# First full raw-Bass kernel: layer norm, polar-orthogonalised chunk-parallel RMS recurrence, complex-magnitude FFN and residual, with hand-placed semaphores on five engines

A Trainium2 kernel in raw Bass, reviewed for correctness before it was run.

## The reference

~~~python
import numpy as np
import jax
import jax.numpy as jnp
def _softmax(x, axis=-1):
    return jax.nn.softmax(x, axis=axis)
def _gelu(x):
    return jax.nn.gelu(x, approximate=True)
def _silu(x):
    return jax.nn.silu(x)
def _sigmoid(x):
    return jax.nn.sigmoid(x)
def _layernorm(x, axis=-1, eps=1e-05):
    m = jnp.mean(x, axis=axis, keepdims=True)
    v = jnp.var(x, axis=axis, keepdims=True)
    return (x - m) / jnp.sqrt(v + eps)
def _scatter_add(tgt, idx, src, axis=0):
    return tgt.at[idx].add(src)
def _segment_sum(src, seg, n):
    return jax.ops.segment_sum(src, seg, n)
kernel_name = 'mk_prb_d1_jaxref_r8_68d156'
def setup_inputs(seed: int=0):
    np.random.seed(seed)
    _w = jnp.asarray
    def _L0_attn_setup():
        import jax, jax.numpy as jnp
        import numpy as np
        EPS = 1e-06
        def rms(z):
            return z / jnp.sqrt(jnp.mean(z * z, axis=-1, keepdims=True) + EPS)
        def polar_orthogonal(W, iters=12):
            X = W / (jnp.linalg.norm(W) + 1e-08)
            def body(X, _):
                Xn = 1.5 * X - 0.5 * (X @ X.T @ X)
                return (Xn, None)
            X, _ = jax.lax.scan(body, X, None, length=iters)
            return X
        def _reference_tuple_inner(x, Wq, Wv, Wc, identity, W_lh, W_rh):
            B, T, C = x.shape
            O_lh = polar_orthogonal(W_lh)
            O_rh = polar_orthogonal(W_rh)
            q = jnp.einsum('btc,dc->btd', x, Wq)
            v = jnp.einsum('btc,dc->btd', x, Wv)
            def step(h, q_t):
                h_new = rms(h @ O_lh.T + q_t @ O_rh.T)
                return (h_new, h_new)
            h0 = jnp.broadcast_to(identity, (B, C))
            _, qs = jax.lax.scan(step, h0, jnp.swapaxes(q, 0, 1))
            qs = jnp.swapaxes(qs, 0, 1)
            Y = jnp.einsum('btc,dc->btd', qs * v, Wc)
            return (Y, qs)
        key = jax.random.key(seed)
        ks = jax.random.split(key, 8)
        B, T, C = (4, 512, 128)
        s = 1.0 / np.sqrt(C)
        x = jax.random.normal(ks[0], (B, T, C), dtype=jnp.float32)
        Wq = jax.random.normal(ks[1], (C, C), dtype=jnp.float32) * s
        Wv = jax.random.normal(ks[2], (C, C), dtype=jnp.float32) * s
        Wc = jax.random.normal(ks[3], (C, C), dtype=jnp.float32) * s
        identity = jax.random.uniform(ks[4], (C,), dtype=jnp.float32)
        W_lh = jax.random.normal(ks[5], (C, C), dtype=jnp.float32) * s
        W_rh = jax.random.normal(ks[6], (C, C), dtype=jnp.float32) * s
        return {'x': x, 'Wq': Wq, 'Wv': Wv, 'Wc': Wc, 'identity': identity, 'W_lh': W_lh, 'W_rh': W_rh}
    _L0_attn_in = _L0_attn_setup()
    def _L0_ffn_setup():
        import jax, jax.numpy as jnp
        import numpy as np
        INPUT_SIZE = 128
        OUTPUT_SIZE = 128
        key = jax.random.key(seed)
        kx, kt, kp, ktn, kpn = jax.random.split(key, 5)
        x = jax.random.normal(kx, (8, 256, INPUT_SIZE), dtype=jnp.float32)
        theta = jax.random.normal(kt, (INPUT_SIZE, OUTPUT_SIZE), dtype=jnp.float32) * 0.02
        phi = jax.random.normal(kp, (INPUT_SIZE, OUTPUT_SIZE), dtype=jnp.float32) * 0.02
        theta_noise = jax.random.normal(ktn, (INPUT_SIZE, OUTPUT_SIZE), dtype=jnp.float32) * 0.01
        phi_noise = jax.random.normal(kpn, (INPUT_SIZE, OUTPUT_SIZE), dtype=jnp.float32) * 0.01
        return {'x': x, 'theta': theta, 'phi': phi, 'theta_noise': theta_noise, 'phi_noise': phi_noise}
    _L0_ffn_in = _L0_ffn_setup()
    _d = {'L0_attn_x': _L0_attn_in['x'], 'L0_attn_Wq': _L0_attn_in['Wq'], 'L0_attn_Wv': _L0_attn_in['Wv'], 'L0_attn_Wc': _L0_attn_in['Wc'], 'L0_attn_identity': _L0_attn_in['identity'], 'L0_attn_W_lh': _L0_attn_in['W_lh'], 'L0_attn_W_rh': _L0_attn_in['W_rh'], 'L0_ffn_theta': _L0_ffn_in['theta'], 'L0_ffn_phi': _L0_ffn_in['phi'], 'L0_ffn_theta_noise': _L0_ffn_in['theta_noise'], 'L0_ffn_phi_noise': _L0_ffn_in['phi_noise']}
    _x0 = _d['L0_attn_x']
    _d['L0_attn_x'] = jax.random.normal(jax.random.fold_in(jax.random.key(seed), 1), (8, 512, 128), dtype=_x0.dtype)
    del _x0
    return _d
def reference(L0_attn_x, L0_attn_Wq, L0_attn_Wv, L0_attn_Wc, L0_attn_identity, L0_attn_W_lh, L0_attn_W_rh, L0_ffn_theta, L0_ffn_phi, L0_ffn_theta_noise, L0_ffn_phi_noise):
    def _L0_attn_ref(x, Wq, Wv, Wc, identity, W_lh, W_rh):
        import jax, jax.numpy as jnp
        import numpy as np
        EPS = 1e-06
        def rms(z):
            return z / jnp.sqrt(jnp.mean(z * z, axis=-1, keepdims=True) + EPS)
        def polar_orthogonal(W, iters=12):
            X = W / (jnp.linalg.norm(W) + 1e-08)
            def body(X, _):
                Xn = 1.5 * X - 0.5 * (X @ X.T @ X)
                return (Xn, None)
            X, _ = jax.lax.scan(body, X, None, length=iters)
            return X
        def _reference_tuple_inner(x, Wq, Wv, Wc, identity, W_lh, W_rh):
            B, T, C = x.shape
            O_lh = polar_orthogonal(W_lh)
            O_rh = polar_orthogonal(W_rh)
            q = jnp.einsum('btc,dc->btd', x, Wq)
            v = jnp.einsum('btc,dc->btd', x, Wv)
            def step(h, q_t):
                h_new = rms(h @ O_lh.T + q_t @ O_rh.T)
                return (h_new, h_new)
            h0 = jnp.broadcast_to(identity, (B, C))
            _, qs = jax.lax.scan(step, h0, jnp.swapaxes(q, 0, 1))
            qs = jnp.swapaxes(qs, 0, 1)
            Y = jnp.einsum('btc,dc->btd', qs * v, Wc)
            return (Y, qs)
        return _reference_tuple_inner(x, Wq, Wv, Wc, identity, W_lh, W_rh)[0]
    def _L0_ffn_ref(x, theta, phi, theta_noise, phi_noise):
        import jax, jax.numpy as jnp
        import numpy as np
        INPUT_SIZE = 128
        OUTPUT_SIZE = 128
        real = jnp.einsum('bti,io->bto', x, jnp.cos(theta + theta_noise))
        imag = jnp.einsum('bti,io->bto', x, jnp.sin(phi + phi_noise))
        return jnp.sqrt(real * real + imag * imag)
    x = L0_attn_x
    xn = _layernorm(x, axis=-1)
    x = x + _L0_attn_ref(xn, L0_attn_Wq, L0_attn_Wv, L0_attn_Wc, L0_attn_identity, L0_attn_W_lh, L0_attn_W_rh) + _L0_ffn_ref(xn, L0_ffn_theta, L0_ffn_phi, L0_ffn_theta_noise, L0_ffn_phi_noise)
    return x
_drawn_inputs = setup_inputs
def setup_inputs(seed=0):
    import zlib
    import numpy as np
    out = dict(_drawn_inputs(seed))
    spreads = {}
    factors = {'L0_attn_identity': 4.661, 'L0_ffn_theta': 8.0, 'L0_ffn_theta_noise': 8.0}
    for name, (base, spread) in spreads.items():
        noise = np.random.default_rng([zlib.crc32(name.encode()), seed]).standard_normal(out[name].shape)
        drawn = base * np.exp(spread * noise) if base else spread * noise
        out[name] = jnp.asarray(drawn.astype(out[name].dtype))
    for name, factor in factors.items():
        out[name] = (out[name] * factor).astype(out[name].dtype)
    return out
~~~

## The kernel

A first version; none has passed the check yet.

The kernel computes the whole layer in fp32 with explicit semaphores. The 512-step recurrence is cut into 32 chunks of 16 steps per batch row. All 256 chunks run together as two groups of 128 columns, and each pass starts every chunk from its predecessor's previous end state. States stay unnormalised inside a chunk and carry a running RMS, so the reciprocal is needed only at chunk edges and in the output tail. After four passes the edges are compared with the previous pass, the output is written, and a flag decides whether the remaining 28 passes and a second tail run.

~~~python
from contextlib import ExitStack
import math
import concourse.bass as bass
from concourse import mybir
ALU = mybir.AluOpType
ACT = mybir.ActivationFunctionType
F32 = mybir.dt.float32
I32 = mybir.dt.int32
AX = mybir.AxisListType
LN_EPS = 1e-5
RMS_EPS = 1e-6
NORM_EPS = 1e-8
POLAR_ITERS = 12
STEPS = 16
WARM = 4
TOL = 4e-6
TWO_PI_A = 6.28125
TWO_PI_B = 0.0019350051879882812
TWO_PI_C = 2.0 * math.pi - TWO_PI_A - TWO_PI_B
ROUND = 12582912.0
SIN_MAX = 3.1415925
def bass_layer(nc, x, Wq, Wv, Wc, identity, W_lh, W_rh, theta, phi, theta_noise, phi_noise, out):
    B, T, C = x.shape
    P = C
    NCHUNK = T // STEPS
    GROUPS = B * NCHUNK // P
    GB = B // GROUPS
    TILES = GROUPS * STEPS
    GW = GROUPS * P
    assert P == 128 and GROUPS == 2 and GB * NCHUNK == P
    BANK = 512
    ctx = ExitStack()
    with ctx:
        def sb(name, shape, dt=F32):
            return ctx.enter_context(nc.sbuf_tensor(name, shape, dt))
        def sem(name):
            return ctx.enter_context(nc.semaphore(name))
        bank = [ctx.enter_context(nc.psum_tensor(f"bank{i}", [P, BANK], F32)) for i in range(8)]
        X = sb("X", [P, GROUPS, STEPS, C])
        XN = sb("XN", [P, GROUPS, STEPS, C])
        XNT = sb("XNT", [P, STEPS * GW])
        UT = sb("UT", [P, STEPS * GW])
        VT = sb("VT", [P, STEPS * GW])
        WT = sb("WT", [P, STEPS * GW])
        RT = sb("RT", [P, STEPS * GW])
        OUT = sb("OUT", [P, GROUPS, STEPS, C])
        EDGE = [sb(f"EDGE{g}", [P, GB, NCHUNK + 1]) for g in range(GROUPS)]
        EDGE_RI = [sb(f"EDGE_RI{g}", [P, GB, NCHUNK + 1]) for g in range(GROUPS)]
        START = [sb(f"START{g}", [P, P]) for g in range(GROUPS)]
        SQ = [sb(f"SQ{g}", [P, P]) for g in range(GROUPS)]
        MIX = [sb(f"MIX{g}", [P, P]) for g in range(GROUPS)]
        Q = [sb(f"Q{g}", [1, P]) for g in range(GROUPS)]
        MV = sb("MV", [P, TILES, 2])
        STATS = sb("STATS", [P, TILES, 6])
        RSTD = sb("RSTD", [P, TILES])
        SD = sb("SD", [P, TILES])
        WQ = sb("WQ", [P, P])
        WV = sb("WV", [P, P])
        WC = sb("WC", [P, P])
        WVT = sb("WVT", [P, P])
        WCT = sb("WCT", [P, P])
        MT = sb("MT", [P, P])
        WP = [sb(f"WP{m}", [P, P]) for m in range(2)]
        PX = [sb(f"PX{m}", [P, P]) for m in range(2)]
        PXT = [sb(f"PXT{m}", [P, P]) for m in range(2)]
        PP = [sb(f"PP{m}", [P, P]) for m in range(2)]
        SSW = sb("SSW", [P, 2])
        NRM = sb("NRM", [P, 2])
        NRE = sb("NRE", [P, 2])
        NRI = sb("NRI", [P, 2])
        H0 = sb("H0", [P, 1])
        IDENT = sb("IDENT", [P, P])
        IDENT15 = sb("IDENT15", [P, P])
        MEAN = sb("MEAN", [P, P])
        ONES = sb("ONES", [P, P])
        ONE_ROW = sb("ONE_ROW", [1, P])
        EPS_ROW = sb("EPS_ROW", [1, P])
        EPS_LN = sb("EPS_LN", [P, 1])
        ANG = sb("ANG", [P, 2, P])
        NOISE = sb("NOISE", [P, 2, P])
        TURN = sb("TURN", [P, 2, P])
        CS = sb("CS", [P, 2 * P])
        FSQ = sb("FSQ", [P, 2, BANK])
        FS = sb("FS", [P, 2, 2, P])
        FR = sb("FR", [P, 2, 2, P])
        RINV = sb("RINV", [P, TILES])
        DIFF = [sb(f"DIFF{g}", [P, P]) for g in range(GROUPS)]
        SAME = sb("SAME", [P, GROUPS])
        SAMES = sb("SAMES", [1, GROUPS])
        FLAG = sb("FLAG", [1, 2], I32)
        x_view = x.rearrange("(g b) (k j) c -> g (b k) j c", g=GROUPS, j=STEPS)
        out_view = out.rearrange("(g b) (k j) c -> g (b k) j c", g=GROUPS, j=STEPS)
        XQ = 4
        QS = STEPS // XQ
        names = """w_loaded h0_loaded ang_loaded consts_ready ident_ready
            polar_ss polar_tot polar_nrm polar_inv polar_nre polar_x0 w_transposed wt_copied
            gram_done pp_done next_done px_copied pxt_copied
            stats_done mv_done sd_done rstd_done xn_done xt_done xt_copied mt_done mt_copied
            u_done u_copied v_done v_copied ang_sum turn_a turn_b turn_c turn_d turn_e cs_done
            ffn_done ffn_sq ffn_sum ffn_root xf_done
            edge_init start_saved pv_done rt_done rinv_done y_done out_done
            same_e same_d same_q same_done same_tot flag_ready stored edge_same""".split()
        S = {n: sem(n) for n in names}
        x_loaded = [sem(f"x_loaded{q}") for q in range(XQ)]
        w_ready = [sem(f"w_ready{g}") for g in range(GROUPS)]
        y_ready = [sem(f"y_ready{g}") for g in range(GROUPS)]
        m_ready = [sem(f"m_ready{g}") for g in range(GROUPS)]
        sq_ready = [sem(f"sq_ready{g}") for g in range(GROUPS)]
        q_ready = [sem(f"q_ready{g}") for g in range(GROUPS)]
        s_ready = [sem(f"s_ready{g}") for g in range(GROUPS)]
        r_ready = [sem(f"r_ready{g}") for g in range(GROUPS)]
        ri_ready = [sem(f"ri_ready{g}") for g in range(GROUPS)]
        Y = [bank[0], bank[1]]
        SUM = [bank[2], bank[3]]
        FILL = bank[4:8]
        GRAM = [bank[0], bank[1]]
        NEXT = [bank[2], bank[3]]
        NEXTT = [bank[4], bank[5]]
        PRE = [bank[6], bank[7]]
        def cols(j, g):
            return bass.ds(j * GW + g * P, P)
        def edge_new(buf):
            return buf[:, :, 1:NCHUNK + 1]
        def edge_old(buf):
            return buf[:, :, 0:NCHUNK]
        def split(ap):
            return ap.rearrange("p (b k) -> p b k", b=GB)
        def state(j, g):
            return edge_new(EDGE[g]) if j is LAST else WT[:, cols(j, g)]
        LAST = "last"
        block = ctx.enter_context(nc.Block())
        @block.sync
        def _(sp):
            for src, dst in ((W_lh, WP[0]), (W_rh, WP[1]), (Wq, WQ), (Wv, WV), (Wc, WC)):
                sp.dma_start(dst[:, :], src).then_inc(S["w_loaded"], 16)
            for q in range(XQ):
                for g in range(GROUPS):
                    sp.dma_start(X[:, g, q * QS:(q + 1) * QS, :],
                                 x_view[g, :, q * QS:(q + 1) * QS, :]).then_inc(x_loaded[q], 16)
            def store(t):
                for j in range(QS, STEPS + 1, QS):
                    sp.wait_ge(S["out_done"], t * TILES + j * GROUPS)
                    for g in range(GROUPS):
                        sp.dma_start(out_view[g, :, j - QS:j, :],
                                     OUT[:, g, j - QS:j, :]).then_inc(S["stored"], 16)
                sp.wait_ge(S["stored"], 16 * (t + 1) * XQ * GROUPS)
            store(0)
            sp.wait_ge(S["flag_ready"], 1)
            more = sp.value_load(FLAG[0:1, 0:1], min_val=0, max_val=1)
            with sp.If(more > 0):
                store(1)
            sp.end_ifs()
        @block.gpsimd
        def _(pool):
            pool.memset(IDENT[:, :], 0.0).then_inc(S["ident_ready"], 1)
            pool.wait_ge(S["ident_ready"], 1)
            pool.affine_select(out=IDENT[:, :], in_=IDENT[:, :], compare_op=ALU.not_equal, fill=1.0, base=0,
                               pattern=[[-1, P]], channel_multiplier=1).then_inc(S["ident_ready"], 1)
            def pass_pool(p):
                for g in range(GROUPS):
                    pool.wait_ge(ri_ready[g], p + 1)
                    pool.tensor_tensor(split(START[g][:, :]), edge_new(EDGE[g]), edge_new(EDGE_RI[g]),
                                       ALU.mult).then_inc(S["start_saved"], 1)
                for j in range(STEPS - 1):
                    for g in range(GROUPS):
                        pool.wait_ge(r_ready[g], p * STEPS + j + 1)
                        pool.tensor_tensor(Q[g][:, :], RT[0:1, cols(j, g)], RT[0:1, cols(j, g)],
                                           ALU.mult).then_inc(q_ready[g], 1)
            pool.wait_ge(S["edge_init"], 5)
            with pool.Fori(0, WARM) as p:
                pass_pool(p)
            pool.wait_ge(S["flag_ready"], 1)
            more = pool.value_load(FLAG[0:1, 0:1], min_val=0, max_val=1)
            with pool.If(more > 0):
                with pool.Fori(WARM, NCHUNK) as p:
                    pass_pool(p)
            pool.end_ifs()
        @block.scalar
        def _(act):
            for src, dst in ((theta, ANG[:, 0, :]), (phi, ANG[:, 1, :]),
                             (theta_noise, NOISE[:, 0, :]), (phi_noise, NOISE[:, 1, :])):
                act.dma_start(dst, src).then_inc(S["ang_loaded"], 16)
            act.dma_start(H0[:, :], identity.rearrange("(c a) -> c a", a=1)).then_inc(S["h0_loaded"], 16)
            act.wait_ge(S["turn_e"], 1)
            act.activation(CS[:, :], ANG[:, :, :].rearrange("p a n -> p (a n)"), ACT.Sin).then_inc(S["cs_done"], 1)
            act.wait_ge(S["polar_tot"], 1)
            act.activation(NRM[:, :], PRE[0][:, 0:2], ACT.Sqrt).then_inc(S["polar_nrm"], 1)
            def polar(it):
                for m in range(2):
                    act.wait_ge(S["next_done"], it * 4 + 2 * m + 2)
                    act.copy(PX[m][:, :], NEXT[m][:, 0:P]).then_inc(S["px_copied"], 1)
            with act.Fori(0, POLAR_ITERS) as it:
                polar(it)
            for q in range(XQ):
                act.wait_ge(S["mv_done"], (q + 1) * QS * GROUPS)
                sl = slice(q * QS * GROUPS, (q + 1) * QS * GROUPS)
                act.activation(SD[:, sl], MV[:, sl, 1:2].rearrange("p t o -> p (t o)"), ACT.Sqrt,
                               bias=EPS_LN[:, :]).then_inc(S["sd_done"], 1)
            for i in range(TILES // 4):
                act.wait_ge(S["xt_done"], i + 1)
                act.copy(XNT[:, i * BANK:(i + 1) * BANK], PRE[i % 2][:, :]).then_inc(S["xt_copied"], 1)
            for i in range(TILES // 4):
                act.wait_ge(S["u_done"], i + 1)
                act.copy(UT[:, i * BANK:(i + 1) * BANK], FILL[i % 2][:, :]).then_inc(S["u_copied"], 1)
                act.wait_ge(S["v_done"], i + 1)
                act.copy(VT[:, i * BANK:(i + 1) * BANK], FILL[2 + i % 2][:, :]).then_inc(S["v_copied"], 1)
            for i in range(TILES // 2):
                act.wait_ge(S["ffn_done"], i + 1)
                if i >= 2:
                    act.wait_ge(S["ffn_sum"], i - 1)
                act.activation(FSQ[:, i % 2, :], FILL[i % 2][:, :], ACT.Square).then_inc(S["ffn_sq"], 1)
                act.wait_ge(S["ffn_sum"], i + 1)
                if i >= 2:
                    act.wait_ge(S["xf_done"], i - 1)
                act.activation(FR[:, i % 2], FS[:, i % 2], ACT.Sqrt).then_inc(S["ffn_root"], 1)
            def pass_act(p):
                for j in range(STEPS):
                    n = p * STEPS + j
                    for g in range(GROUPS):
                        w = edge_new(EDGE[g]) if j == STEPS - 1 else split(WT[:, cols(j, g)])
                        act.wait_ge(w_ready[g], n + 1)
                        act.activation(split(SQ[g][:, :]), w, ACT.Square).then_inc(sq_ready[g], 1)
                        act.wait_ge(s_ready[g], n + 1)
                        act.activation(RT[:, cols(j, g)], SUM[g][:, 0:P], ACT.Sqrt).then_inc(r_ready[g], 1)
            with act.Fori(0, WARM) as p:
                pass_act(p)
            act.wait_ge(S["flag_ready"], 1)
            more = act.value_load(FLAG[0:1, 0:1], min_val=0, max_val=1)
            with act.If(more > 0):
                with act.Fori(WARM, NCHUNK) as p:
                    pass_act(p)
            act.end_ifs()
        @block.vector
        def _(dve):
            dve.memset(ONES[:, :], 1.0).then_inc(S["consts_ready"], 1)
            dve.memset(MEAN[:, :], 1.0 / C).then_inc(S["consts_ready"], 1)
            dve.memset(ONE_ROW[:, :], 1.0).then_inc(S["consts_ready"], 1)
            dve.memset(EPS_ROW[:, :], RMS_EPS).then_inc(S["consts_ready"], 1)
            dve.memset(EPS_LN[:, :], LN_EPS).then_inc(S["consts_ready"], 1)
            for g in range(GROUPS):
                dve.memset(EDGE[g][:, :, :], 0.0).then_inc(S["edge_init"], 1)
                dve.memset(EDGE_RI[g][:, :, :], 1.0).then_inc(S["edge_init"], 1)
            dve.wait_ge(S["w_loaded"], 5 * 16)
            for m in range(2):
                dve.tensor_tensor_reduce(out=PP[m][:, :], in0=WP[m][:, :], in1=WP[m][:, :], scale=1.0, scalar=0.0,
                                         op0=ALU.mult, op1=ALU.add,
                                         accum_out=SSW[:, m:m + 1]).then_inc(S["polar_ss"], 1)
            dve.wait_ge(S["ident_ready"], 2)
            dve.tensor_scalar(IDENT15[:, :], IDENT[:, :], 1.5, None, ALU.mult).then_inc(S["consts_ready"], 1)
            dve.wait_ge(S["h0_loaded"], 16)
            dve.wait_ge(S["edge_init"], 4)
            for g in range(GROUPS):
                dve.tensor_scalar(EDGE[g][:, :, 0:1], EDGE[g][:, :, 0:1], H0[:, 0:1], None,
                                  ALU.add).then_inc(S["edge_same"], 1)
            dve.wait_ge(S["edge_same"], GROUPS)
            dve.sem_inc(S["edge_init"], 1)
            for g in range(GROUPS):
                dve.sem_inc(ri_ready[g], 1)
            dve.wait_ge(S["ang_loaded"], 4 * 16)
            dve.tensor_tensor(ANG[:, :, :], ANG[:, :, :], NOISE[:, :, :], ALU.add).then_inc(S["ang_sum"], 1)
            dve.wait_ge(S["ang_sum"], 1)
            dve.tensor_scalar(ANG[:, 0, :], ANG[:, 0, :], math.pi / 2, None, ALU.add).then_inc(S["ang_sum"], 1)
            dve.wait_ge(S["ang_sum"], 2)
            dve.tensor_scalar(TURN[:, :, :], ANG[:, :, :], 0.5 / math.pi, ROUND, ALU.mult,
                              ALU.add).then_inc(S["turn_a"], 1)
            dve.wait_ge(S["turn_a"], 1)
            dve.tensor_scalar(TURN[:, :, :], TURN[:, :, :], ROUND, None, ALU.subtract).then_inc(S["turn_b"], 1)
            dve.wait_ge(S["turn_b"], 1)
            for n, part in enumerate((TWO_PI_A, TWO_PI_B, TWO_PI_C)):
                dve.scalar_tensor_tensor(out=ANG[:, :, :], in0=TURN[:, :, :], scalar=-part, in1=ANG[:, :, :],
                                         op0=ALU.mult, op1=ALU.add).then_inc(S["turn_c"], 1)
                dve.wait_ge(S["turn_c"], n + 1)
            dve.tensor_scalar(ANG[:, :, :], ANG[:, :, :], SIN_MAX, -SIN_MAX, ALU.min,
                              ALU.max).then_inc(S["turn_e"], 1)
            dve.wait_ge(S["polar_nrm"], 1)
            dve.tensor_scalar(NRE[:, :], NRM[:, :], NORM_EPS, None, ALU.add).then_inc(S["polar_nre"], 1)
            dve.wait_ge(S["polar_nre"], 1)
            dve.reciprocal(NRI[:, :], NRE[:, :]).then_inc(S["polar_inv"], 1)
            dve.wait_ge(S["polar_inv"], 1)
            dve.wait_ge(S["w_transposed"], 1)
            for m in range(2):
                dve.tensor_scalar(PX[m][:, :], WP[m][:, :], NRI[:, m:m + 1], None,
                                  ALU.mult).then_inc(S["polar_x0"], 1)
                dve.tensor_scalar(PXT[m][:, :], PRE[1][:, m * P:(m + 1) * P], NRI[:, m:m + 1], None,
                                  ALU.mult).then_inc(S["polar_x0"], 1)
            dve.tensor_copy(WVT[:, :], PRE[1][:, 2 * P:3 * P]).then_inc(S["wt_copied"], 1)
            dve.tensor_copy(WCT[:, :], PRE[1][:, 3 * P:4 * P]).then_inc(S["wt_copied"], 1)
            with dve.Fori(0, POLAR_ITERS) as it:
                for m in range(2):
                    dve.wait_ge(S["gram_done"], it * 2 + m + 1)
                    dve.scalar_tensor_tensor(out=PP[m][:, :], in0=GRAM[m][:, 0:P], scalar=-0.5,
                                             in1=IDENT15[:, :], op0=ALU.mult, op1=ALU.add).then_inc(S["pp_done"], 1)
                for m in range(2):
                    dve.wait_ge(S["next_done"], it * 4 + 2 * m + 2)
                    dve.tensor_copy(PXT[m][:, :], NEXTT[m][:, 0:P]).then_inc(S["pxt_copied"], 1)
            for q in range(XQ):
                dve.wait_ge(x_loaded[q], 16 * GROUPS)
                tiles = [(j, g) for j in range(q * QS, (q + 1) * QS) for g in range(GROUPS)]
                for j, g in tiles:
                    t = j * GROUPS + g
                    dve.bn_stats(STATS[:, t, :], X[:, g, j, :]).then_inc(S["stats_done"], 1)
                for j, g in tiles:
                    t = j * GROUPS + g
                    dve.wait_ge(S["stats_done"], t + 1)
                    dve.bn_aggr(MV[:, t, :], STATS[:, t, :]).then_inc(S["mv_done"], 1)
                n = len(tiles)
                dve.wait_ge(S["sd_done"], q + 1)
                dve.reciprocal(RSTD[:, q * n:(q + 1) * n], SD[:, q * n:(q + 1) * n]).then_inc(S["rstd_done"], 1)
                dve.wait_ge(S["rstd_done"], q + 1)
                for j, g in tiles:
                    t = j * GROUPS + g
                    dve.tensor_scalar(XN[:, g, j, :], X[:, g, j, :], MV[:, t, 0:1], RSTD[:, t:t + 1],
                                      ALU.subtract, ALU.mult).then_inc(S["xn_done"], 1)
            dve.wait_ge(S["mt_done"], 1)
            dve.tensor_copy(MT[:, :], GRAM[0][:, 0:P]).then_inc(S["mt_copied"], 1)
            for i in range(TILES // 2):
                dve.wait_ge(S["ffn_sq"], i + 1)
                if i >= 2:
                    dve.wait_ge(S["ffn_root"], i - 1)
                sq = FSQ[:, i % 2, :].rearrange("p (t a c) -> p t a c", t=2, a=2)
                dve.tensor_tensor(FS[:, i % 2], sq[:, :, 0, :], sq[:, :, 1, :], ALU.add).then_inc(S["ffn_sum"], 1)
                dve.wait_ge(S["ffn_root"], i + 1)
                dve.tensor_tensor(XN[:, :, i, :], X[:, :, i, :], FR[:, i % 2], ALU.add).then_inc(S["xf_done"], 1)
            def pass_dve(p):
                for j in range(STEPS):
                    n = p * STEPS + j
                    for g in range(GROUPS):
                        if j == 0:
                            dve.wait_ge(ri_ready[g], p + 1)
                            dve.wait_ge(y_ready[g], n + 1)
                            dve.tensor_tensor(split(MIX[g][:, :]), split(Y[g][:, 0:P]), edge_old(EDGE_RI[g]),
                                              ALU.mult).then_inc(m_ready[g], 1)
                            dve.wait_ge(m_ready[g], n + 1)
                            dve.tensor_tensor(WT[:, cols(j, g)], MIX[g][:, :], UT[:, cols(j, g)],
                                              ALU.add).then_inc(w_ready[g], 1)
                            continue
                        dve.wait_ge(r_ready[g], n)
                        dve.tensor_tensor(MIX[g][:, :], UT[:, cols(j, g)], RT[:, cols(j - 1, g)],
                                          ALU.mult).then_inc(m_ready[g], 1)
                        dve.wait_ge(y_ready[g], n + 1)
                        dve.wait_ge(m_ready[g], n + 1)
                        if j == STEPS - 1:
                            dve.wait_ge(S["start_saved"], (p + 1) * GROUPS)
                            dve.tensor_tensor(edge_new(EDGE[g]), split(MIX[g][:, :]), split(Y[g][:, 0:P]),
                                              ALU.add).then_inc(w_ready[g], 1)
                        else:
                            dve.tensor_tensor(WT[:, cols(j, g)], MIX[g][:, :], Y[g][:, 0:P],
                                              ALU.add).then_inc(w_ready[g], 1)
                for g in range(GROUPS):
                    dve.wait_ge(r_ready[g], p * STEPS + STEPS)
                    dve.reciprocal(edge_new(EDGE_RI[g]), split(RT[:, cols(STEPS - 1, g)])).then_inc(ri_ready[g], 1)
            def tail_dve(t):
                dst = PV
                for j in range(STEPS - 1):
                    dve.tensor_tensor(dst[:, j * GW:(j + 1) * GW], VT[:, j * GW:(j + 1) * GW],
                                      WT[:, j * GW:(j + 1) * GW], ALU.mult).then_inc(S["pv_done"], 1)
                for g in range(GROUPS):
                    dve.tensor_tensor(split(dst[:, cols(STEPS - 1, g)]), split(VT[:, cols(STEPS - 1, g)]),
                                      edge_new(EDGE[g]), ALU.mult).then_inc(S["pv_done"], 1)
                dve.wait_ge(S["rt_done"], t + 1)
                dve.reciprocal(RINV[:, :], SUM[0][:, 0:TILES]).then_inc(S["rinv_done"], 1)
                dve.wait_ge(S["rinv_done"], t + 1)
                if t:
                    dve.wait_ge(S["stored"], 16 * XQ * GROUPS)
                for i in range(TILES):
                    j, g = divmod(i, GROUPS)
                    dve.wait_ge(S["y_done"], t * TILES + i + 1)
                    dve.scalar_tensor_tensor(out=OUT[:, g, j, :], in0=FILL[i % 4][:, 0:P], scalar=RINV[:, i:i + 1],
                                             in1=XN[:, g, j, :], op0=ALU.mult,
                                             op1=ALU.add).then_inc(S["out_done"], 1)
            PV = XNT
            dve.wait_ge(S["u_copied"], TILES // 4)
            dve.wait_ge(S["v_copied"], TILES // 4)
            with dve.Fori(0, WARM) as p:
                pass_dve(p)
            for g in range(GROUPS):
                dve.wait_ge(ri_ready[g], WARM + 1)
                dve.tensor_tensor(split(DIFF[g][:, :]), edge_new(EDGE[g]), edge_new(EDGE_RI[g]),
                                  ALU.mult).then_inc(S["same_e"], 1)
            for g in range(GROUPS):
                dve.wait_ge(S["same_e"], g + 1)
                dve.tensor_tensor(DIFF[g][:, :], DIFF[g][:, :], START[g][:, :], ALU.subtract).then_inc(S["same_d"], 1)
            for g in range(GROUPS):
                dve.wait_ge(S["same_d"], g + 1)
                dve.tensor_tensor(DIFF[g][:, :], DIFF[g][:, :], DIFF[g][:, :], ALU.mult).then_inc(S["same_q"], 1)
            for g in range(GROUPS):
                dve.wait_ge(S["same_q"], g + 1)
                dve.tensor_scalar(DIFF[g][:, :], DIFF[g][:, :], TOL * TOL, None, ALU.is_le, ALU.add,
                                  accum_out=SAME[:, g:g + 1]).then_inc(S["same_done"], 1)
            dve.wait_ge(S["same_tot"], 1)
            dve.tensor_copy(SAMES[:, :], SUM[1][0:1, 0:GROUPS]).then_inc(S["same_e"], 1)
            dve.wait_ge(S["same_e"], GROUPS + 1)
            dve.tensor_tensor(SAMES[:, 0:1], SAMES[:, 0:1], SAMES[:, 1:2], ALU.add).then_inc(S["same_e"], 1)
            dve.wait_ge(S["same_e"], GROUPS + 2)
            dve.tensor_scalar(FLAG[:, 0:1], SAMES[:, 0:1], GROUPS * P * P - 0.5, None,
                              ALU.is_lt).then_inc(S["flag_ready"], 1)
            tail_dve(0)
            dve.wait_ge(S["flag_ready"], 1)
            more = dve.value_load(FLAG[0:1, 0:1], min_val=0, max_val=1)
            with dve.If(more > 0):
                with dve.Fori(WARM, NCHUNK) as p:
                    pass_dve(p)
                tail_dve(1)
            dve.end_ifs()
        @block.tensor
        def _(pe):
            pe.wait_ge(S["consts_ready"], 6)
            pe.wait_ge(S["ident_ready"], 2)
            pe.wait_ge(S["w_loaded"], 5 * 16)
            pe.wait_ge(S["polar_ss"], 2)
            pe.matmul(PRE[0][:, 0:2], ONES[:, :], SSW[:, :], start=True, stop=True).then_inc(S["polar_tot"], 1)
            for i, w in enumerate((WP[0], WP[1], WV, WC)):
                last = pe.transpose(PRE[1][:, i * P:(i + 1) * P], w[:, :], IDENT[:, :])
            last.then_inc(S["w_transposed"], 1)
            pe.wait_ge(S["polar_x0"], 4)
            with pe.Fori(0, POLAR_ITERS) as it:
                for m in range(2):
                    pe.wait_ge(S["px_copied"], it * 2)
                    pe.wait_ge(S["pxt_copied"], it * 2)
                    pe.matmul(GRAM[m][:, 0:P], PX[m][:, :], PX[m][:, :], start=True,
                              stop=True).then_inc(S["gram_done"], 1)
                for m in range(2):
                    pe.wait_ge(S["pp_done"], it * 2 + m + 1)
                    pe.matmul(NEXTT[m][:, 0:P], PP[m][:, :], PXT[m][:, :], start=True,
                              stop=True).then_inc(S["next_done"], 1)
                    pe.matmul(NEXT[m][:, 0:P], PXT[m][:, :], PP[m][:, :], start=True,
                              stop=True).then_inc(S["next_done"], 1)
            pe.wait_ge(S["wt_copied"], 2)
            for i in range(TILES // 4):
                pe.wait_ge(S["xn_done"], 4 * i + 4)
                if i >= 2:
                    pe.wait_ge(S["xt_copied"], i - 1)
                for k in range(4):
                    j, g = divmod(4 * i + k, GROUPS)
                    last = pe.transpose(PRE[i % 2][:, k * P:(k + 1) * P], XN[:, g, j, :], IDENT[:, :])
                last.then_inc(S["xt_done"], 1)
            pe.wait_ge(S["pxt_copied"], POLAR_ITERS * 2)
            pe.wait_ge(S["px_copied"], POLAR_ITERS * 2)
            pe.matmul(GRAM[0][:, 0:P], WQ[:, :], PXT[1][:, :], start=True, stop=True).then_inc(S["mt_done"], 1)
            pe.wait_ge(S["mt_copied"], 1)
            pe.wait_ge(S["xt_copied"], TILES // 4)
            for i in range(TILES // 4):
                pe.wait_ge(S["xt_copied"], i + 1)
                if i >= 2:
                    pe.wait_ge(S["u_copied"], i - 1)
                pe.matmul(FILL[i % 2][:, :], MT[:, :], XNT[:, i * BANK:(i + 1) * BANK], start=True,
                          stop=True).then_inc(S["u_done"], 1)
                if i >= 2:
                    pe.wait_ge(S["v_copied"], i - 1)
                pe.matmul(FILL[2 + i % 2][:, :], WVT[:, :], XNT[:, i * BANK:(i + 1) * BANK], start=True,
                          stop=True).then_inc(S["v_done"], 1)
            pe.wait_ge(S["cs_done"], 1)
            pe.wait_ge(S["u_copied"], TILES // 4)
            for i in range(TILES // 2):
                if i >= 2:
                    pe.wait_ge(S["ffn_sq"], i - 1)
                for g in range(GROUPS):
                    last = pe.matmul(FILL[i % 2][:, g * 2 * P:(g + 1) * 2 * P], XNT[:, cols(i, g)], CS[:, :],
                                     start=True, stop=True)
                last.then_inc(S["ffn_done"], 1)
            for g in range(GROUPS):
                pe.wait_ge(S["edge_init"], 5)
                pe.matmul(split(Y[g][:, 0:P]), PXT[0][:, :], edge_old(EDGE[g]), start=True,
                          stop=True).then_inc(y_ready[g], 1)
            def pass_pe(p):
                for j in range(STEPS):
                    n = p * STEPS + j
                    for g in range(GROUPS):
                        pe.wait_ge(w_ready[g], n + 1)
                        w = edge_old(EDGE[g]) if j == STEPS - 1 else split(WT[:, cols(j, g)])
                        pe.matmul(split(Y[g][:, 0:P]), PXT[0][:, :], w, start=True,
                                  stop=True).then_inc(y_ready[g], 1)
                        if j:
                            pe.wait_ge(q_ready[g], p * (STEPS - 1) + j)
                        q = Q[g] if j else ONE_ROW
                        pe.matmul(SUM[g][:, 0:P], EPS_ROW[:, :], q[:, :], start=True, stop=False)
                        pe.wait_ge(sq_ready[g], n + 1)
                        pe.matmul(SUM[g][:, 0:P], MEAN[:, :], SQ[g][:, :], start=False,
                                  stop=True).then_inc(s_ready[g], 1)
            def tail_pe(t):
                PV = XNT
                for g in range(GROUPS):
                    pe.wait_ge(r_ready[g], (NCHUNK if t else WARM) * STEPS)
                for i in range(TILES):
                    j, g = divmod(i, GROUPS)
                    last = pe.matmul(SUM[0][:, i:i + 1], RT[0:1, cols(j, g)], ONE_ROW[0:1, 0:1],
                                     start=True, stop=True)
                last.then_inc(S["rt_done"], 1)
                for i in range(TILES):
                    j, g = divmod(i, GROUPS)
                    if j < STEPS - 1:
                        pe.wait_ge(S["pv_done"], t * (STEPS + 1) + j + 1)
                    else:
                        pe.wait_ge(S["pv_done"], t * (STEPS + 1) + j + g + 1)
                    if t * TILES + i >= 4:
                        pe.wait_ge(S["out_done"], t * TILES + i - 3)
                    pe.matmul(FILL[i % 4][:, 0:P], PV[:, cols(j, g)], WCT[:, :], start=True,
                              stop=True).then_inc(S["y_done"], 1)
            with pe.Fori(0, WARM) as p:
                pass_pe(p)
            pe.wait_ge(S["same_done"], GROUPS)
            pe.matmul(SUM[1][:, 0:GROUPS], ONES[:, :], SAME[:, :], start=True, stop=True).then_inc(S["same_tot"], 1)
            tail_pe(0)
            pe.wait_ge(S["flag_ready"], 1)
            more = pe.value_load(FLAG[0:1, 0:1], min_val=0, max_val=1)
            with pe.If(more > 0):
                with pe.Fori(WARM, NCHUNK) as p:
                    pass_pe(p)
                tail_pe(1)
            pe.end_ifs()
_INS = ['L0_attn_x', 'L0_attn_Wq', 'L0_attn_Wv', 'L0_attn_Wc', 'L0_attn_identity', 'L0_attn_W_lh', 'L0_attn_W_rh',
        'L0_ffn_theta', 'L0_ffn_phi', 'L0_ffn_theta_noise', 'L0_ffn_phi_noise']
_OUTS = [((8, 512, 128), 'float32')]
def kernel(**inputs):
    import numpy as _np
    import concourse.bacc as _bacc
    from concourse import mybir as _mybir
    from concourse.bass_utils import run_bass_kernel_spmd as _run
    nc = _bacc.Bacc("TRN2", target_bir_lowering=False, num_devices=1)
    arrays, args = {}, []
    for name in _INS:
        a = _np.ascontiguousarray(inputs[name])
        arrays[f"in_{name}_dram"] = a
        args.append(nc.dram_tensor(f"in_{name}_dram", a.shape, _mybir.dt.from_np(a.dtype), kind="ExternalInput").ap())
    for i, (shape, dtype) in enumerate(_OUTS):
        dt = _mybir.dt.from_np(_np.dtype(dtype))
        args.append(nc.dram_tensor(f"out_{i}_dram", shape, dt, kind="ExternalOutput").ap())
    bass_layer(nc, *args)
    r = _run(nc, [arrays], core_ids=[0])
    return r.results[0]["out_0_dram"]
~~~

## The check

The check is the build for the chip, then a run in the instruction-level simulator with its race detector on. The run must end, and the outputs must be finite and agree with the reference within bounds. The ways it can end:

A. it passes
B. a data race: two accesses to the same memory (SBUF, PSUM or DRAM) that nothing orders, a PSUM bank conflict among them
C. a semaphore race: a wait that different increments can meet, or an increment or clear that is not ordered with a wait and can change what the wait sees
D. deadlock or hang: instructions wait on each other for ever, whether the build finds the cycle, the simulator stops, or the run times out
E. NaN or inf turns up in an output or on the way
F. wrong values: finite, but they differ from the reference by more than the check allows
G. a read of memory that was never written or still holds another tile's data, or an access out of bounds
H. the build refuses the kernel: no space, an operand or instruction that the hardware rules do not allow, or a check of the builder such as low-precision accumulation
I. the chip stops the program with an error

## The review, before the run

**Polar loop.** `GRAM`, `NEXT`, `NEXTT` and `PRE` are pairs of separate banks. `next_done` rises by four per trip, and both copiers wait for `it * 4 + 2 * m + 2`, after both products of that `m`. PE re-enters on `px_copied` and `pxt_copied` at `it * 2`, so no operand or bank is rewritten early. The algebra holds: `PP` is symmetric, `NEXT` is X·PP and `NEXTT` is PP·Xᵀ.

**Bank reuse.** Banks 6 and 7 pass from `PRE` to `FILL[2:4]` after `xt_copied` reaches 8. Banks 4 and 5 pass from `NEXTT` after `pxt_copied` reaches 24. Bank 0 becomes `Y[0]` after `mt_copied`. In the FFN, PE waits for `ffn_sq` at `i - 1` before reusing a bank. FSQ, FS and FR each have a two-back wait.

**Recurrence counts, n = 16p + j.**
- `y_ready` starts at 1 from the initial edge product, so DVE's `n + 1` means the product of step n−1. PE rewrites `Y[g]` only after `w_ready` reaches n+1, which DVE raises after its read of Y.
- `SUM[g]` for j ≥ 1: `q_ready` at 15p + j follows Pool's wait for `r_ready` at 16p + j, so ACT has read the old sum.
- `SUM[g]` for j = 0 has no direct wait. `w_ready` there follows `ri_ready` at p+1, which follows the DVE wait for `r_ready` at 16p. It is ordered.
- `Q[g]` is rewritten after `r_ready`, which follows PE's read. `SQ[g]` is rewritten after `s_ready`.
- `EDGE` is rewritten at j = 15 after `start_saved` reaches 2(p+1), so Pool has read the old edge and its reciprocal. The reciprocal rewrite comes later still.
- RT and WT columns are rewritten one pass later. Every reader is behind the `r_ready`, `q_ready` and `y_ready` chain.

**Convergence test and tails.** `START` is rewritten in pass 4 only after `flag_ready`, which follows `DIFF`. The tail raises `pv_done` 15 + 2 = 17 times, matching `t * (STEPS + 1)`. For t = 1, i = 0, PE waits for `out_done` at 29, the reader of tile 28 in the same bank. `stored` totals 128 per tail and is waited on as a total. `OUT` is rewritten only after that. All engines load FLAG after `flag_ready`.

**Same-engine DVE dependencies.** MIX, RSTD, RINV, DIFF and SAMES each have a wait. MV is covered by `sd_done`. The last XN writes have no wait of their own, but later DVE completions are observed before the tail reads XN. That argument needs in-order completion.

**DMA semaphores.** `w_loaded`, `ang_loaded` and each `x_loaded[q]` are waited on only at their full totals, so partial increments cannot satisfy a wait.

**Uninitialised reads.** WT's last 256 columns are never written, but step 15 uses `EDGE[g]` everywhere. FLAG's second word is not read. EDGE and EDGE_RI are fully set by memset.

**Space and shapes.** Eight 16 KiB buffers plus small ones come to about 165 KiB per partition. The Trainium skill's SBUF page gives about 208 KiB usable. PSUM is exactly eight banks. There are 78 semaphores. The `(b k)` merge in `x_view` has matching strides.

**PSUM flags.** Several `start=True` outputs share a bank in the transposes, the FFN and the RT columns. The Trainium skill's PSUM page says such a start clears the status bits and not the data. None of these outputs accumulates across the others, so they are safe.

**Numerics.** Scaling by r gives w' = O·w + u·r, with eps·r² added through the K=1 product, which is exact algebra. Growth over 16 steps is a few hundred at most. A contraction of about 0.7 per step gives roughly 0.003 per pass. Four passes should reach fp32 noise, and otherwise 32 passes are exact. Angles stay below π.

**Least trust.** The builder forms deserve it. `MV[:, sl, 1:2].rearrange("p t o -> p (t o)")` merges a step-2 dimension with a size-one dimension. `tensor_scalar(..., None, ALU.is_le, ALU.add, accum_out=...)` names a second op without a second scalar. Register arithmetic in loop waits and `If` on five engines add to this. No ordering fault remained after tracing.

Chances: A 63, B 9, C 3, D 4, E 1, F 6, G 2, H 11, I 1.

Forecast: A

## The result

The version passed the check.

## Why

The version passed, so the build accepted every form in it and the race detector found no unordered pair on the path that ran. No earlier try and no run with a part left out is shown. What follows is read from the code.

**Chunk edges.** `EDGE[g]` is read by Pool (`START`), by PE (`edge_old`) and by ACT (the last Square), and DVE rewrites it at the last step. `dve.wait_ge(S["start_saved"], (p + 1) * GROUPS)` holds the rewrite until Pool has read the old edge. The wait on `y_ready[g]` at n + 1 covers PE's product from the previous edge. Without the `start_saved` wait, only the chains from Pool's later squares through `q_ready` would order the two, and they would rest on Pool finishing in order.

**The recurrence's shared PSUM.** Inside a pass PE overwrites `Y[g]` only after `pe.wait_ge(w_ready[g], n + 1)`, and DVE raises that count after reading Y. At steps j ≥ 1, `SUM[g]` is guarded by `q_ready` at 15p + j, which follows ACT's read through `r_ready`. At j = 0 there is no such wait, but `w_ready` carries the order. DVE gives it only behind `ri_ready` at p + 1, which for p > 0 follows `r_ready` at 16p. DVE's own wait for `r_ready` at the end of the previous pass is a link of this chain.

**Early flag.** `flag_ready` is raised before `tail_dve(0)`, so ACT and Pool may enter the second loop while the first tail still runs. ACT cannot overwrite RT there, because it first needs `w_ready[g]`, and DVE raises that only after its tail has seen `rt_done` and every `y_done`. Pool may rewrite `START` at once. Its only reader, the DIFF subtraction, is finished before `flag_ready` is raised. Raising the flag before that subtraction would have opened a race.

**Counts in the tail.** Each tail raises `pv_done` 15 + 2 = 17 times, which matches `t * (STEPS + 1)`. The stores of one tail add 8 × 16 = 128 to `stored`. Both SP and `if t: dve.wait_ge(S["stored"], 16 * XQ * GROUPS)` wait for that whole total, so partial DMA increments cannot meet the wait.

**Unwritten columns.** The last 256 columns of WT are never written. `edge_new(EDGE[g])` stands in for them at step 15 and in the tail. A single loop over all `STEPS` in `tail_dve` would have read memory that nothing had written.

**Numbers.** With h = w/r, the next root is sqrt(mean(w'²) + eps·r²). The K=1 matmul with `EPS_ROW` and `Q[g]` adds exactly that last term, and `ONE_ROW` serves step 0, where the start is already normalised. `RINV` divides per token after the output product, which is legal because the projection is linear.

**Not settled.** The result does not say whether `If(more > 0)` was taken. If it was not, the second loop and `tail_*(1)` were built but never executed, and they rest on reading alone. The contraction rate behind four passes was not measured. The last two `xf_done` increments meet no wait, so the tail's read of XN rests on DVE finishing in order. The pass shows that the check accepts this and does not show why.

## On a chip

The Trainium skill's VectorE page reports stale same-engine reads when no semaphore stands between two adjacent operations, and the last XN writes have no wait of their own, although many later DVE operations separate them from the tail's read. The Trainium skill's ScalarE page gives `Sqrt` a loose error budget of 65536 ULP, though it reports at most 58 ULP measured over [1,2), and the recurrence takes a square root at every step, so accuracy on silicon is open. Nothing shown is a chip run.

## The review in hindsight

The forecast was right. What decided it was counting with n = 16p + j instead of trusting the names, above all the remark that "`SUM[g]` for j = 0 has no direct wait", followed by the chain through `ri_ready` and `r_ready` that closes it. The builder forms it trusted least, the `rearrange` of `MV` and the `is_le` with `accum_out`, were accepted.

Three points are weaker than they read. "A contraction of about 0.7 per step" was assumed and not derived from the inputs. The code protects the result in another way: each pass makes one more chunk exact, and the flag asks for the remaining passes if any edge element moved by more than `TOL` in the fourth pass. The space estimate of about 165 KiB is somewhat high, since the declared buffers come to about 158 KiB, which changes nothing. The review also said little about ACT and Pool entering the second loop during the first tail, which needed its own argument through `w_ready`.

## What to carry to other kernels

In hand-synchronised loops, look for the one step of a trip that lacks the wait its siblings have, and follow the chain that must replace it back to the last reader. When a flag releases several engines into a second phase, check for each engine what stops its first write from passing readers still in the first phase. A semaphore fed by several DMAs in flight together should be waited on only at the full total they bring it to, since the Trainium skill's DMA page says that an intermediate value does not tell which bytes have landed.
